# A change to a kernel

A Trainium2 kernel in Tile. Each change is traced through the code before it is run; then its result is given, and at the end why.

## The inputs

From the reference program:

~~~python
kernel_name = 'mk_conv_seq_d2_conv_nchw64_a23f2e'
~~~

The reference program's inputs, by name, type and shape:

~~~text
x: float32 [16, 64, 128, 128]
L0_conv_w1: float32 [64, 64, 20, 20]
L1_conv_gn1_w: float32 [64]
L1_conv_gn1_b: float32 [64]
L1_conv_afno_w1: float32 [2, 4, 16, 16]
L1_conv_afno_b1: float32 [2, 4, 16]
L1_conv_afno_w2: float32 [2, 4, 16, 16]
L1_conv_afno_b2: float32 [2, 4, 16]
L1_conv_gn2_w: float32 [64]
L1_conv_gn2_b: float32 [64]
L1_conv_fe_w: float32 [64, 64]
L1_conv_fe_b: float32 [64]
L1_conv_g1_w: float32 [128, 64]
L1_conv_g1_b: float32 [128]
L1_conv_bn1_g: float32 [128]
L1_conv_bn1_b: float32 [128]
L1_conv_bn1_rm: float32 [128]
L1_conv_bn1_rv: float32 [128]
L1_conv_ca_w1: float32 [8, 128]
L1_conv_ca_b1: float32 [8]
L1_conv_ca_w2: float32 [128, 8]
L1_conv_ca_b2: float32 [128]
L1_conv_g2_w: float32 [64, 128]
L1_conv_g2_b: float32 [64]
L1_conv_bn2_g: float32 [64]
L1_conv_bn2_b: float32 [64]
L1_conv_bn2_rm: float32 [64]
L1_conv_bn2_rv: float32 [64]
L1_conv_g3_w: float32 [16, 64]
L1_conv_g3_b: float32 [16]
L1_conv_shared_w: float32 [2, 64, 64]
L1_conv_shared_b: float32 [2, 64]
L1_conv_expert_w: float32 [16, 64, 64]
L1_conv_expert_b: float32 [16, 64]
~~~

## The kernel

This version passes the check below. Parts that the changes do not touch are left out, as marked.

~~~python
import math
from collections import deque
from contextlib import ExitStack
import numpy as np
import concourse.bass as bass
import concourse.tile as tile
from concourse import mybir
from concourse._compat import with_exitstack
F32 = mybir.dt.float32
AF = mybir.ActivationFunctionType
ALU = mybir.AluOpType
AX = mybir.AxisListType
PSUM = bass.MemoryType.PSUM
DRAM = bass.MemoryType.DRAM
NB, C, N = 16, 64, 128
K = 20
NM = K * K
CH = 100
MD = 32
W1 = 64
NE, TOPK = 16, 4
EPS = 1e-5
HR, KC = 52, 105
KU = KC + 2
CL = C // 2
NSL = 8
(V_FEB, V_GN2W, V_GN2B, V_G1B, V_BN1G, V_BN1B, V_BN1M, V_BN1V, V_CAB1, V_CAB2, V_G2B, V_BN2G,
 V_BN2B, V_BN2M, V_BN2V) = range(15)
V_B1, V_SHB, V_EXB = 15, 17, 19
V_N = V_EXB + NE
def blur_matrix(n):
    x = np.arange(-4, 5, dtype=np.float32)
    k = np.exp(np.float32(-0.5) * x ** 2)
    k = (k / k.sum()).astype(np.float64)
    m = np.zeros((n, n))
    for i in range(n):
        for t in range(9):
            m[i, min(max(i + t - 4, 0), n - 1)] += k[t]
    return m
def constant_tables():
    th = 2 * np.pi / N
    n, k20, m32 = np.arange(N), np.arange(K), np.arange(MD)
    mask = (np.abs(np.fft.fftfreq(N)) <= 0.25).astype(np.float64)
    blur = blur_matrix(N)
    ang = th * np.outer(n, k20)
    fwd1 = np.zeros((N, W1))
    fwd1[:, :2 * K] = np.stack([np.cos(ang), np.sin(ang)], -1).reshape(N, 2 * K)
    fwd2 = np.zeros((N, K, 2, W1))
    for k1 in range(K):
        ph = ang + th * (k1 + k20)[None, :]
        fwd2[:, k1, 0, :K] = 0.5 * (np.cos(ang) - np.sin(ph))
        fwd2[:, k1, 1, :K] = 0.5 * (-np.sin(ang) - np.cos(ph))
    fwd2[..., K:2 * K] = fwd2[..., (-k20) % K]
    e = np.exp(1j * th * np.outer(n, np.arange(K + 1)))
    e1, e2 = blur @ e, mask[:, None] * (blur @ e)
    a32 = th * np.outer(m32, n)
    inv1, inv2 = np.zeros((128, 2, N)), np.zeros((KU, N))
    for r in (0, 64):
        inv1[r:r + 32, 0], inv1[r + 32:r + 64, 0] = np.cos(a32), -np.sin(a32)
        inv1[r:r + 21, 1], inv1[r + 32:r + 52, 1] = e1.real.T, -e1.imag.T[1:]
    cj = np.where(m32 == 0, 1.0, 2.0)[:, None] / N
    inv2[:32], inv2[32:64] = cj * np.cos(a32), -cj * np.sin(a32)
    inv2[64:85], inv2[85:105] = e2.real.T, -e2.imag.T[1:]
    inv2[KC], inv2[KC + 1] = inv2[:32].sum(0), inv2[32:64].sum(0)
    c, s = np.cos(a32).sum(0), np.sin(a32).sum(0)
    bias = np.array([[c, s], [-s, c]])
    by_half = lambda t: t.reshape(-1, 2, 2, N // 2).transpose(0, 1, 3, 2).reshape(-1, 2 * N)
    inv1, bias = by_half(inv1), by_half(bias)
    fm = np.exp(-1j * th * np.outer(m32, n))
    p1, q1, p2, q2 = fm @ e1, fm @ e1.conj(), fm @ e2, fm @ e2.conj()
    spec = np.zeros((K, K, MD, MD), complex)
    f1 = np.concatenate([e1.real, e1.imag[:, 1:]], 1)
    f2 = np.concatenate([e2.real, e2.imag[:, 1:], np.ones((N, 1))], 1)
    r1, r2 = np.linalg.qr(f1, mode="r"), np.linalg.qr(f2, mode="r")
    m1, m2 = e1.mean(0), e2.mean(0)
    mean, dev = np.zeros((K, K)), np.zeros((41 * 42, K, K))
    for k2 in range(K):
        for k1 in range(K):
            spec[k2, k1] = 0.5 * (
                np.outer(p1[:, k1], p2[:, k2]) + np.outer(q1[:, k1], q2[:, k2])
                + 1j * np.outer(p1[:, k1 + 1], p2[:, k2 + 1])
                - 1j * np.outer(q1[:, k1 + 1], q2[:, k2 + 1])
            )
            mean[k2, k1] = (m1[k1] * m2[k2] + 1j * m1[k1 + 1] * m2[k2 + 1]).real
            z = np.zeros((41, 42))
            z[k1, k2] += 1
            if k1 and k2:
                z[20 + k1, 20 + k2] -= 1
            z[k1 + 1, 21 + k2] -= 1
            z[21 + k1, k2 + 1] -= 1
            z[0, 41] -= mean[k2, k1]
            dev[:, k2, k1] = (r1 @ z @ r2.T).ravel()
    k2s = np.argsort(k20 % 2, kind="stable")
    spec = spec[k2s].swapaxes(2, 3).reshape(NM, MD * MD) / N
    spec = np.stack([spec.real, spec.imag], 1)
    mean, dev = mean[k2s], dev[:, k2s]
    dev = np.triu(np.linalg.qr(dev.reshape(41 * 42, NM), mode="r")) / N
    def chunked(a):
        a = a.reshape(4, CH, -1)
        return a.transpose(1, 0, 2)
    sel = np.zeros((CH, 5, 32))
    for loc in range(5):
        sel[loc * K + k20, loc, k20] = 1
    half = np.arange(128) % 64
    grp = (half[:, None] // 8 == half[None, :] // 8) / 16.0
    e_, f_ = np.meshgrid(np.arange(NE), np.arange(NE), indexing="ij")
    pick = np.concatenate([f_ < e_, f_ == e_, np.broadcast_to(np.arange(TOPK), (NE, TOPK)),
                           64 * np.arange(NE)[:, None]], 1)
    out = {
        "fwd1": fwd1,
        "fwd2": fwd2.reshape(N, 2 * K * W1),
        "inv1": inv1,
        "inv2": inv2,
        "bias": bias,
        "spec": chunked(spec.reshape(NM, 2 * MD * MD)),
        "dev": chunked(dev.T.copy()),
        "mean": chunked(np.repeat(mean.reshape(NM, 1), C, 1)),
        "blurc": np.concatenate([blur_matrix(C).T * 2.0 ** -14] * 2),
        "sel": sel.reshape(CH, 5 * 32),
        "grp": grp,
        "pick": pick,
        "half": half[:, None],
        "ident": half[:, None] == np.arange(C)[None, :],
    }
    return {k: np.ascontiguousarray(v, dtype=np.float32) for k, v in out.items()}
@with_exitstack
def hartley_afno_moe_kernel(ctx: ExitStack, tc: tile.TileContext, a: dict, out: bass.AP):
    nc = tc.nc
    P = 128
    const = ctx.enter_context(tc.tile_pool(name="const", bufs=1))
    dram = ctx.enter_context(tc.tile_pool(name="dram", bufs=1, space=DRAM))
    def load(pool, name, shape, eng=None):
        t = pool.tile(shape, F32, name=name + "_sb", tag=name)
        src = a[name]
        if len(shape) == 3 and len(src.shape) == 2:
            src = src.rearrange("p (a b) -> p a b", b=shape[2])
        (eng or nc.sync).dma_start(t, src)
        return t
    on_modes = ExitStack()
    otp = on_modes.enter_context(tc.tile_pool(name="ot", bufs=1, side="right"))
    ot = otp.tile([CH, 4, NB * C], F32, name="ot")
    od = dram.tile([NB, K, C, K], F32, name="od")
    ond = dram.tile([NB, K, C, K], F32, name="ond")
    gs1 = const.tile([P, 2, NB], F32, name="gs1")
    o1d = dram.tile([NB, 2, C, MD * MD], F32, name="o1d")
    exd = dram.tile([NE, C, C + 1], F32, name="exd")
    with tc.tile_pool(name="modes", bufs=1) as mp:
        x2 = mp.tile([P, 2, NB, NM], F32, name="x2")
        wk = mp.tile([P, K // 2 + 1, K, C], F32, name="wk")
        gb = blur_matrix(NB)
        with tc.tile_pool(name="f_x", bufs=10) as xp, tc.tile_pool(name="f_t", bufs=2) as tp, \
                tc.tile_pool(name="f_c", bufs=1) as fc, \
                tc.tile_pool(name="f_p1", bufs=4, space=PSUM) as pp1, \
                tc.tile_pool(name="f_p2", bufs=2, space=PSUM) as pp2:
            fwd1 = load(fc, "fwd1", [P, W1], nc.gpsimd)
            fwd2 = None
            wn = fc.tile([P, K, C], F32, name="wn")
            seen = set()
            def along_columns(b, t1):
                ps = pp2.tile([P, K // 2, W1], F32, name="ps2")
                for m in range(K // 2):
                    for t in range(2):
                        for h in range(2):
                            j = 2 * (2 * m + h) + t
                            nc.tensor.matmul(ps[h * C:(h + 1) * C, m, :], lhsT=t1[:, j, :],
                                             rhs=fwd2[:, j, :], start=(t == 0), stop=(t == 1))
                pn = tp.tile([P, K // 2, K], F32, name="pn")
                nc.scalar.copy(pn, ps[:, :, K:2 * K])
                xm = tp.tile([P, K, K], F32, name="xm")
                for half, op in ((0, ALU.add), (1, ALU.subtract)):
                    to = xm[half * C:(half + 1) * C]
                    nc.vector.tensor_tensor(to[:, 0:1], ps[0:C, 0:1, 0:K], pn[0:C, 0:1], op)
                    nc.vector.tensor_tensor(to[:, 2:K:2], ps[0:C, 1:, 0:K],
                                            pn[0:C, K // 2 - 1:0:-1], op)
                    nc.vector.tensor_tensor(to[:, 1:K:2], ps[C:P, :, 0:K],
                                            pn[C:P, ::-1], op)
                xf = xm.rearrange("p a b -> p (a b)")
                for bo in range(NB):
                    g = float(gb[bo, b])
                    if g == 0.0:
                        continue
                    to = x2[:, 0, bo, :]
                    if bo in seen:
                        nc.vector.scalar_tensor_tensor(to, xf, g, to, ALU.mult, ALU.add)
                    else:
                        nc.vector.tensor_scalar(to, xf, g, None, ALU.mult)
                        seen.add(bo)
                    if not gb[bo, b + 1:].any():
                        nc.scalar.mul(x2[0:C, 1, bo], x2[C:P, 0, bo], -1.0)
                        nc.scalar.copy(x2[C:P, 1, bo], x2[0:C, 0, bo])
            behind = None
            for b in range(NB):
                t1 = tp.tile([P, 2 * K, C], F32, name="t1")
                for c0 in range(0, C, 8):
                    xt = xp.tile([P, 8, N], F32, name="xt")
                    nc.sync.dma_start(xt, a["x"][b, :, c0:c0 + 8])
                    ps = pp1.tile([P, 8, W1], F32, name="ps1")
                    for i in range(8):
                        for h in range(2):
                            cols = slice(h * 64, (h + 1) * 64)
                            nc.tensor.matmul(ps[cols, i, :], lhsT=xt[:, i, cols],
                                             rhs=fwd1, start=True, stop=True)
                    src = ps[:, :, 0:2 * K].rearrange("p c j -> p j c")
                    nc.scalar.copy(t1[:, :, c0:c0 + 8], src)
                    if c0 == 8 and behind:
                        along_columns(*behind)
                behind = (b, t1)
                fwd2 = fwd2 or load(fc, "fwd2", [P, 2 * K, W1])
                if 0 < b <= K // 2 + 1:
                    k = b - 1
                    nc.scalar.copy(wk[C:P, k, 0], wn[C:P, 0])
                    nc.scalar.copy(wk[C:P, k, 1:K], wn[C:P, K - 1:0:-1])
                if b <= K // 2:
                    nc.sync.dma_start(wk[0:C, b], a["w"][b])
                    nc.sync.dma_start(wn[C:P], a["w"][(-b) % K])
            along_columns(*behind)
        sc = on_modes.enter_context(tc.tile_pool(name="s_c", bufs=1, side="right"))
        blurc = load(sc, "blurc", [P, C])
        dev = load(sc, "dev", [CH, 4, NM])
        mean = load(sc, "mean", [CH, 4, C])
        gn1 = load(sc, "gn1", [P, 2, C])
        ident = load(sc, "ident", [P, C])
        sel = load(sc, "sel", [CH, 5, 32])
        w1 = load(sc, "w1", [P, 2, P])
        vec = load(const, "vec", [P, V_N])
        spec = load(sc, "spec", [CH, 4, 2 * MD * MD])
        exw = load(sc, "exw", [P, C, NE])
        with tc.tile_pool(name="m_o", bufs=1) as op, \
                tc.tile_pool(name="m_p", bufs=2, space=PSUM) as pp, \
                tc.tile_pool(name="m_p2", bufs=4, space=PSUM) as pp2:
            om = [op.tile([P, NB, NM // 2], F32, name=f"om{h}") for h in range(2)]
            lok, upk = (t[h * C:(h + 1) * C].rearrange("o b (k2 k1) -> o k1 k2 b", k1=K)
                        for h, t in enumerate(om))
            for k1 in range(K // 2 + 1):
                ps = pp.tile([P, K // 2, 2, NB, 2], F32, name="psm")
                for m in range(K // 2):
                    k = k1 * K + 2 * m
                    for h in range(2):
                        nc.tensor.matmul(ps[h * C:(h + 1) * C, m].rearrange("p a b q -> p (a b q)"),
                                         lhsT=wk[:, k1, 2 * m + h, :], rhs=x2[:, :, :, k:k + 2],
                                         start=True, stop=True)
                lo, up = ps[0:C, :, :, :, 0], ps[C:P, :, :, :, 1]
                nc.scalar.copy(lok[:, k1], lo[:, :, 0])
                nc.vector.tensor_copy(upk[:, k1], up[:, :, 0])
                if k1 % (K // 2):
                    nc.scalar.copy(lok[:, K - k1, 0:1], lo[:, 0:1, 1])
                    nc.scalar.copy(lok[:, K - k1, K // 2 - 1:0:-1], lo[:, 1:, 1])
                    nc.vector.tensor_copy(upk[:, K - k1, ::-1], up[:, :, 1])
            for b0 in range(0, NB, 8):
                for cc in range(2):
                    pq = [pp2.tile([CH, 8, C], F32, name="pst") for h in range(2)]
                    for i in range(8):
                        for h, (m0, m1) in ((0, (0, C)), (1, (C, CH)), (1, (0, C)), (0, (C, CH))):
                            g = slice(h * C, (h + 1) * C)
                            nc.tensor.matmul(pq[h][m0:m1, i, :],
                                             lhsT=om[h][g, b0 + i, cc * CH + m0:cc * CH + m1],
                                             rhs=blurc[g], start=True, stop=True)
                    for h in range(2):
                        dst = ot[:, 2 * h + cc, b0 * C:(b0 + 8) * C]
                        src = pq[h].rearrange("p b c -> p (b c)")
                        if h:
                            nc.scalar.copy(dst, src)
                        else:
                            nc.vector.tensor_copy(dst, src)
    s3 = ctx.enter_context(ExitStack())
    pool = lambda name, bufs, **kw: s3.enter_context(tc.tile_pool(name=name, bufs=bufs, **kw))
    kp, smp, sp = pool("k", 1), pool("small", 2), pool("spc", 2)
    v2 = load(kp, "v2", [P, 2, C])
    v2a = kp.tile([P, 2, 2, CL], F32, name="v2a")
    v2b = kp.tile([P, 2, 2, CL], F32, name="v2b")
    b2 = kp.tile([2, C], F32, name="b2t")
    for ri in range(2):
        nc.sync.dma_start(b2[ri:ri + 1], a["b2"][32 * ri:32 * ri + 1, 0:C])
    bias = load(kp, "bias", [2, 2, N])
    b2r = kp.tile([P, 2, C], F32, name="b2r")
    b2x = dram.tile([2, N, C], F32, name="b2x")
    inv1 = load(kp, "inv1", [P, 2, N])
    inv2 = load(kp, "inv2", [KU, N])
    grp = load(kp, "grp", [P, P])
    few = load(kp, "few", [P, P])
    fe2 = kp.tile([P, C], F32, name="fe2")
    shw = kp.tile([P, 2, C], F32, name="shw2")
    shd = a["shw"].rearrange("p (k o) -> p k o", k=2)
    for hf in range(2):
        rows = slice(hf * C, (hf + 1) * C)
        nc.sync.dma_start(fe2[rows], a["few"][rows, rows])
        nc.sync.dma_start(shw[rows], shd[rows, :, rows])
    g1w = load(kp, "g1w", [P, P])
    ca1 = load(kp, "ca1", [P, 8])
    ca2 = load(kp, "ca2", [8, P])
    g2w = load(kp, "g2w", [P, C])
    g3w = load(kp, "g3w", [C, NE])
    g3b = load(kp, "g3b", [P, NE])
    pick = load(kp, "pick", [NE, 2 * NE + TOPK + 1])
    half_at = load(kp, "half", [P, 1])
    ones_e = kp.tile([NE, P], F32, name="ones_e")
    nc.vector.memset(ones_e, 1.0)
    bm = kp.tile([P, CL, KC], F32, name="bm")
    nc.gpsimd.memset(bm, 0.0)
    mhalf = const.tile([P, 1], F32, name="mhalf")
    nc.vector.memset(mhalf, -0.5)
    root_e = kp.tile([P, TOPK], F32, name="root_e")
    nc.vector.memset(root_e, math.exp(0.5))
    col = lambda i, p=P: vec[0:p, i:i + 1]
    with tc.tile_pool(name="s_w", bufs=2) as sw, tc.tile_pool(name="s_o", bufs=1) as so, \
            tc.tile_pool(name="s_p1", bufs=3, space=PSUM) as pp1, \
            tc.tile_pool(name="s_p2", bufs=2, space=PSUM) as pp2, \
            tc.tile_pool(name="s_p3", bufs=2, space=PSUM) as pp3:
        ones = sc.tile([P, C], F32, name="ones")
        nc.vector.memset(ones, 1.0)
        ext = sc.tile([C, NE, C + 1], F32, name="ext")
        nc.gpsimd.tensor_copy(ext[:, :, 0:C], exw[0:C].rearrange("p o e -> p e o"))
        nc.gpsimd.tensor_copy(ext[:, :, C], vec[0:C, V_EXB:V_EXB + NE])
        nc.gpsimd.dma_start(exd.rearrange("e i o -> i e o"), ext)
        HB, HG = NB // 2, NB // 2 * 8
        QB = NB // 4
        st = sc.tile([P, QB * C], F32, name="st")
        ok = so.tile([P, QB, C, K], F32, name="ok")
        onk = so.tile([P, QB, C, K], F32, name="onk")
        nc.gpsimd.memset(onk, 0.0)
        psm = pp1.tile([P, 512], F32, name="psd")
        halves = [(slice(h * C, (h + 1) * C), slice(h * 512, (h + 1) * 512)) for h in range(2)]
        for kc in range(4):
            for g, cols in halves:
                nc.tensor.matmul(psm[g], lhsT=mean[:, kc, :], rhs=ot[:, kc, cols],
                                 start=(kc == 0), stop=(kc == 3))
        sqs = []
        for g, cols in halves:
            sq = sw.tile([CH, 4, 512], F32, name="sq")
            sqs.append(sq)
            for rc in range(4):
                ps = pp2.tile([P, 512], F32, name="psx")
                for kc in range(rc, 4):
                    nc.tensor.matmul(ps[:CH], lhsT=dev[:, kc, rc * CH:(rc + 1) * CH],
                                     rhs=ot[:, kc, cols], start=(kc == rc), stop=(kc == 3))
                nc.scalar.activation(sq[:, rc], ps[:CH], AF.Square)
        psv = pp1.tile([P, 512], F32, name="psd")
        for rc in range(4):
            for (g, cols), sq in zip(halves, sqs):
                nc.tensor.matmul(psv[g], lhsT=ones[:CH], rhs=sq[:, rc], start=(rc == 0), stop=(rc == 3))
        wc = sc.tile([P, 2, C], F32, name="wc")
        nc.scalar.copy(wc[0:C, 0], w1[0:C, 0, 0:C])
        nc.scalar.copy(wc[0:C, 1], w1[0:C, 1, 0:C])
        nc.scalar.mul(wc[C:P, 0], w1[C:P, 1, C:P], -1.0)
        nc.scalar.copy(wc[C:P, 1], w1[C:P, 0, C:P])
        b1 = sc.tile([P, 1], F32, name="b1")
        for ri in range(2):
            nc.scalar.copy(b1[ri * C:(ri + 1) * C], vec[ri * C:(ri + 1) * C, V_B1 + ri:V_B1 + ri + 1])
        grouped = lambda t: t.rearrange("p (g i) -> p g i", i=8)
        over = lambda t: t.unsqueeze(2).to_broadcast([P, HG, 8])
        small = lambda n, *shape: sc.tile([P, *shape], F32, name=n)
# ... lines 352 to 380 left out
        nc.vector.tensor_tensor(own_s[:, 1], own_s[:, 0], mc, ALU.mult)
        nc.vector.tensor_scalar(own_s[:, 1], own_s[:, 1], -1.0, gc[:, 1:2], ALU.mult, ALU.add)
        for h, (g, _) in enumerate(halves):
            for g2, _ in halves:
                nc.vector.tensor_copy(gs1[g2, :, h * HB:(h + 1) * HB], own_s[g])
        s1 = small("s1", HB, 8, 8)
        nc.vector.tensor_tensor(s1, by_b(y).unsqueeze(3).to_broadcast([P, HB, 8, 8]),
                                grouped(gn1[:, 0]).unsqueeze(1).to_broadcast([P, HB, 8, 8]), ALU.mult)
        s1 = s1.rearrange("p b g i -> p (b g i)")
        for q in range(4):
            g = slice(q * 32, (q + 1) * 32)
            i = q % 2 * QB * C
            nc.vector.tensor_scalar(st[g], s1[g, i:i + QB * C], 1.0, None, ALU.add)
        def modes(m):
            ps = pp1.tile([P, 2, QB * C], F32, name="psd")
            for i in range(2):
                ch, loc = divmod(i * K // 2 + m, 5)
                for q in range(4):
                    nc.tensor.matmul(ps[q * 32:(q + 1) * 32, i], lhsT=sel[:, loc, :],
                                     rhs=ot[:, ch, q * QB * C:(q + 1) * QB * C],
                                     start=True, stop=True)
            nc.vector.tensor_tensor(
                ok[:, :, :, 2 * m:2 * m + 2].rearrange("p b c k -> p k (b c)"), ps,
                st.unsqueeze(1).to_broadcast([P, 2, QB * C]), ALU.mult)
        def modes_out(i):
            nc.scalar.mul(onk[:, i, :, 0:K - 1], ok[:, i, :, 1:K], -1.0)
            for q in range(4):
                nc.gpsimd.dma_start(od[q * QB + i], ok[q * 32:q * 32 + K, i])
                nc.gpsimd.dma_start(ond[q * QB + i], onk[q * 32 + 1:q * 32 + 1 + K, i])
        def layer(b, n, xk, o1):
            cols = slice(n * 512, (n + 1) * 512)
            ps = pp3.tile([P, 512], F32, name="pso")
            for ri in range(2):
                nc.tensor.matmul(ps[ri * C:(ri + 1) * C], lhsT=wc[:, ri], rhs=xk[:, cols],
                                 start=True, stop=True)
            nc.scalar.activation(o1[:, cols], ps, AF.Gelu, bias=b1)
            if n:
                nc.sync.dma_start(o1d[b].rearrange("r c k -> (r c) k"), o1)
        def prepare():
            for hf in range(2):
                cs = slice(hf * CL, (hf + 1) * CL)
                nc.scalar.copy(v2a[0:C, hf], v2[0:C, :, cs])
                nc.scalar.mul(v2a[C:P, hf, 0], v2[C:P, 0, cs], -1.0)
                nc.scalar.copy(v2a[C:P, hf, 1], v2[C:P, 1, cs])
                nc.scalar.copy(v2b[:, hf, 0], v2[:, 1, cs])
                nc.scalar.mul(v2b[0:C, hf, 1], v2[0:C, 0, cs], -1.0)
                nc.scalar.copy(v2b[C:P, hf, 1], v2[C:P, 0, cs])
            ps = pp3.tile([P, 512], F32, name="pso")
            for i in range(2):
                nc.tensor.matmul(ps[:, i * C:(i + 1) * C], lhsT=bias[:, i], rhs=b2, start=True, stop=True)
            nc.scalar.copy(b2r.rearrange("p i c -> p (i c)"), ps[:, 0:2 * C])
            nc.sync.dma_start(b2x.rearrange("i n c -> n i c"), b2r)
            def folded(rows, i_b, i_g, i_b2, i_m, i_v, extra, tag):
                sc_ = kp.tile([P, 1], F32, name="bns" + tag)
                sf_ = kp.tile([P, 1], F32, name="bnf" + tag)
                s_, f_ = sc_[0:rows], sf_[0:rows]
                nc.vector.tensor_scalar(s_, col(i_v, rows), EPS, None, ALU.add)
                nc.gpsimd.tensor_tensor(s_, s_, mhalf[0:rows, 0:1], ALU.pow)
                nc.vector.tensor_tensor(s_, s_, col(i_g, rows), ALU.mult)
                nc.vector.tensor_tensor(f_, col(i_b, rows), col(i_m, rows), ALU.subtract)
                nc.vector.tensor_tensor(f_, f_, s_, ALU.mult)
                nc.vector.tensor_tensor(f_, f_, col(i_b2, rows), ALU.add)
                nc.vector.tensor_scalar(s_, s_, extra, None, ALU.mult)
                return s_, f_
# ... lines 445 to 448 left out
        for b in range(NB):
            xk = sw.tile([P, MD * MD], F32, name="xk")
            o1 = sw.tile([P, MD * MD], F32, name="o1")
            for n in range(2):
                cols = slice(n * 512, (n + 1) * 512)
                ps = pp2.tile([P, 512], F32, name="psx")
                for kc in range(4):
                    for ri in range(2):
                        nc.tensor.matmul(
                            ps[ri * C:(ri + 1) * C], lhsT=ot[:, kc, b * C:(b + 1) * C],
                            rhs=spec[:, kc, ri * 1024 + n * 512:ri * 1024 + (n + 1) * 512],
                            start=(kc == 0), stop=(kc == 3))
                nc.vector.tensor_scalar(xk[:, cols], ps, gs1[:, 0, b:b + 1], None, ALU.mult)
                if n == 0:
                    nc.vector.scalar_tensor_tensor(xk[0:C, 0:1], gs1[0:C, 1, b:b + 1], float(N),
                                                   xk[0:C, 0:1], ALU.mult, ALU.add)
                if behind:
                    layer(*behind)
# ... lines 467 to 473 left out
        layer(*behind)
    on_modes.close()
    with s3:
        up_, hpp, fp, gp, selp = (pool(n, q) for n, q in (
            ("u", 1), ("hp", 14), ("feats", 9), ("g", 7), ("selw", 2)))
        ps1 = pool("ps1", 2, space=PSUM)
        ps2 = pool("ps2", 3, space=PSUM)
        u = up_.tile([P, N, C], F32, name="u")
        nc.sync.dma_start(u[KC:KU], b2x)
        behind_a, behind_d = deque(), deque()
        def on_act(f):
            behind_a.append(f)
        def on_dve(f):
            behind_d.append(f)
            while len(behind_d) > 1:
                behind_d.popleft()()
        def done(left=1):
            while len(behind_a) > left:
                behind_a.popleft()()
        def flush():
            done(0)
            while behind_d:
                behind_d.popleft()()
        def spectrum(box):
            b = box["b"]
            s = box["s"] = sp.tile([P, MD * MD], F32, name="s")
            nc.sync.dma_start(s, o1d[b].rearrange("r c k -> (r c) k"))
            for h in range(2):
                r, i = (0, 32) if h else (64, 96)
                cs = slice(h * CL, (h + 1) * CL)
                for at, q, src in ((r, 0, od), (i, 1, od), (r + 1, 21, od), (i, 21, ond)):
                    nc.sync.dma_start(bm[at:at + K, :, 64 + q:64 + q + K], src[b, :, cs, :])
        def spectrum_f(box, q):
            ps = ps2.tile([P, 16, 2, CL], F32, name="pe")
            for i in range(16):
                j = q * 16 + i
                for h in range(2):
                    for ri, w in enumerate((v2a, v2b)):
                        p0 = h * C + ri * MD
                        nc.tensor.matmul(ps[p0:p0 + MD, i].rearrange("p r c -> p (r c)"),
                                         lhsT=box["s"][:, j * MD:(j + 1) * MD],
                                         rhs=w[:, h].rearrange("p r c -> p (r c)"),
                                         start=True, stop=True)
            def evacuate():
                bmf = bm[:, :, 0:64].rearrange("p c (r j) -> p r c j", r=2)
                nc.scalar.copy(bmf[:, :, :, q * 16:(q + 1) * 16], ps.rearrange("p i r c -> p r c i"))
                if q:
                    box["spectrum"] = True
            on_act(evacuate)
        def rows(box, q):
            if q == 0:
                if "spectrum" not in box:
                    flush()
            ps = ps2.tile([P, 2, 4, N], F32, name="pe")
            for i in range(4):
                for part, h in ((0, 0), (1, 0), (0, 1), (1, 1)):
                    k0 = C * (h ^ part)
                    rs = slice(k0, k0 + (HR if part else C))
                    cs = slice(64, KC) if part else slice(0, 64)
                    nc.tensor.matmul(ps[cs, h, i, :], lhsT=bm[rs, 4 * q + i, cs],
                                     rhs=inv1[rs, part], start=True, stop=True)
            def evacuate():
                dst = u[0:KC].rearrange("p n (h s) -> p h s n", h=2)[:, :, 4 * q:4 * q + 4, :]
                nc.scalar.copy(dst.rearrange("p h s n -> p n h s"),
                               ps[0:KC].rearrange("p h s n -> p n h s"))
                box["rows"] = q + 1
            on_act(evacuate)
        def pixels(box, t):
            if t == 0:
                if box["rows"] < 8:
                    flush()
                box["stats"] = smp.tile([P, 2 * NSL, 6], F32, name="stats")
                box["h"] = []
            ps = ps2.tile([P, 2, 512], F32, name="pe")
            for r in range(8):
                row = t * 8 + r
                nc.tensor.matmul(
                    ps[:, r // 4, r % 4 * N:(r % 4 + 1) * N],
                    lhsT=u[0:KU, 2 * row:2 * row + 2, :].rearrange("p h c -> p (h c)"),
                    rhs=inv2, start=True, stop=True)
            def evacuate():
                h = hpp.tile([P, 2, 512], F32, name="h")
                box["h"].append(h)
                nc.scalar.activation(h, ps, AF.Identity, bias=gs1[:, 1, box["b"]:box["b"] + 1])
                def statistics():
                    for p in range(2):
                        nc.vector.bn_stats(box["stats"][:, 2 * t + p, :], h[:, p])
                    if t == NSL - 1:
                        box["mv"] = smp.tile([P, 2], F32, name="mv")
                        nc.vector.bn_aggr(box["mv"], box["stats"])
                on_dve(statistics)
            on_act(evacuate)
        def norm2(box):
# ... lines 567 to 569 left out
            gmp = ps1.tile([P, 16], F32, name="pa")
            nc.tensor.matmul(gmp[:, 0:1], lhsT=grp, rhs=mv[:, 0:1], start=True, stop=True)
            w = smp.tile([P, 5], F32, name="n2")
            m, d, q, s, t = (w[:, i:i + 1] for i in range(5))
            nc.vector.tensor_copy(m, gmp[:, 0:1])
            nc.vector.tensor_tensor(d, mv[:, 0:1], m, ALU.subtract)
            nc.vector.scalar_tensor_tensor(q, d, d, mv[:, 1:2], ALU.mult, ALU.add)
            yield
            gvp = ps1.tile([P, 16], F32, name="pa")
            nc.tensor.matmul(gvp[:, 0:1], lhsT=grp, rhs=q, start=True, stop=True)
            nc.vector.tensor_scalar(s, gvp[:, 0:1], EPS, None, ALU.add)
            nc.gpsimd.tensor_tensor(s, s, mhalf[:, 0:1], ALU.pow)
            nc.vector.tensor_tensor(s, s, col(V_GN2W), ALU.mult)
# ... lines 583 to 585 left out
            fs = smp.tile([P, C], F32, name="fs")
            nc.vector.tensor_scalar(fs, fe2, s, None, ALU.mult)
            fbp = ps1.tile([P, 16], F32, name="pa")
            nc.tensor.matmul(fbp[:, 0:1], lhsT=few, rhs=t, start=True, stop=True)
            fb = smp.tile([P, 1], F32, name="fb")
            nc.scalar.activation(fb, fbp[:, 0:1], AF.Identity, bias=col(V_FEB))
            box["fs"], box["fb"] = fs, fb
            yield
        def feature(box, t):
            if t == 0:
                box["f"], box["sums"] = [], smp.tile([P, NSL], F32, name="sums")
            if len(box["h"]) <= t:
                flush()
            f = fp.tile([P, 2, 512], F32, name="f")
            box["f"].append(f)
            ps = ps2.tile([P, 2, 512], F32, name="pe")
            for half, p in ((0, 0), (1, 1), (0, 1), (1, 0)):
                rows_ = slice(half * C, (half + 1) * C)
                nc.tensor.matmul(ps[p * C:(p + 1) * C, half], lhsT=box["fs"][rows_],
                                 rhs=box["h"][t][rows_, p], start=True, stop=True)
            def activate():
                nc.scalar.activation(f, ps, AF.Gelu, bias=box["fb"],
                                     accum_out=box["sums"][:, t:t + 1])
                box["features"] = t + 1
            on_act(activate)
        def gate(box):
            if box["features"] < NSL:
                flush()
            gs = smp.tile([P, 1], F32, name="gs")
            nc.vector.tensor_reduce(gs, box["sums"], AX.X, ALU.add)
            z = ps1.tile([P, 16], F32, name="pa")
            nc.tensor.matmul(z[:, 0:1], lhsT=g1w, rhs=gs, start=True, stop=True)
            h1 = smp.tile([P, 1], F32, name="h1")
            nc.scalar.activation(h1, z[:, 0:1], AF.Gelu, bias=bn1f, scale=bn1s)
            yield
            z = ps1.tile([P, 16], F32, name="pa")
            nc.tensor.matmul(z[0:8, 0:1], lhsT=ca1, rhs=h1, start=True, stop=True)
            c1 = smp.tile([8, 1], F32, name="c1")
            nc.scalar.activation(c1, z[0:8, 0:1], AF.Gelu, bias=col(V_CAB1, 8))
            yield
            z = ps1.tile([P, 16], F32, name="pa")
            nc.tensor.matmul(z[:, 0:1], lhsT=ca2, rhs=c1, start=True, stop=True)
            th = smp.tile([P, 1], F32, name="th")
            nc.scalar.activation(th, z[:, 0:1], AF.Tanh, bias=col(V_CAB2))
            hs = smp.tile([P, 1], F32, name="hs")
            nc.vector.scalar_tensor_tensor(hs, th, 1.0, h1, ALU.add, ALU.mult)
            yield
            z = ps1.tile([P, 16], F32, name="pa")
            nc.tensor.matmul(z[0:C, 0:1], lhsT=g2w, rhs=hs, start=True, stop=True)
            h2 = smp.tile([C, NE], F32, name="h2")
            nc.scalar.activation(h2, z[0:C, 0:1].to_broadcast([C, NE]), AF.Gelu, bias=bn2f, scale=bn2s)
            yield
            z = ps1.tile([P, 16], F32, name="pa")
            nc.tensor.matmul(z[0:NE], lhsT=h2, rhs=g3w, start=True, stop=True)
            sco = smp.tile([NE, NE], F32, name="sco")
            nc.vector.tensor_tensor(sco, z[0:NE], g3b[0:NE], ALU.add)
            yield
            own = smp.tile([NE, 1], F32, name="own")
            tmp = smp.tile([NE, NE], F32, name="tmp")
# ... lines 645 to 648 left out
            rank = smp.tile([NE, 1], F32, name="rank")
            nc.vector.tensor_reduce(rank, tmp, AX.X, ALU.add)
            oh = smp.tile([NE, 2, TOPK], F32, name="oh")
# ... lines 652 to 655 left out
            z = ps1.tile([P, 16], F32, name="pa")
            nc.tensor.matmul(z[:, 0:2 * TOPK], lhsT=ones_e, rhs=oh.rearrange("p i k -> p (i k)"),
                             start=True, stop=True)
            wt = smp.tile([P, TOPK], F32, name="wt")
            nc.vector.tensor_copy(wt, z[:, 0:TOPK])
            dv = smp.tile([P, TOPK], F32, name="dv")
            nc.vector.tensor_scalar(dv, wt, wt[:, 0:1], None, ALU.subtract)
            nc.gpsimd.tensor_tensor(dv, root_e, dv, ALU.pow)
            ati = smp.tile([P, TOPK], mybir.dt.int32, name="ati")
            nc.vector.tensor_scalar(ati, z[:, TOPK:2 * TOPK], half_at, None, ALU.add)
            box["wl"] = []
            for k in range(TOPK):
                wl = selp.tile([P, C + 1], F32, name=f"wl{k}")
# ... lines 669 to 673 left out
            den = smp.tile([P, 1], F32, name="den")
            nc.vector.tensor_reduce(den, dv, AX.X, ALU.add)
            nc.vector.reciprocal(den, den)
            wt2 = smp.tile([P, TOPK], F32, name="wt2")
# ... lines 678 to 680 left out
        def expert(box, t, w, bias, share, then=None):
# ... lines 682 to 684 left out
            ps = ps2.tile([P, 2, 512], F32, name="pe")
# ... lines 686 to 689 left out
            def activate():
                g = gp.tile([P, 2, 512], F32, name="g")
                nc.scalar.activation(g, ps, AF.Gelu, bias=bias)
                def add():
                    nc.vector.scalar_tensor_tensor(h, g, share(), h, ALU.mult, ALU.add)
                    if then:
                        then()
                on_dve(add)
            on_act(activate)
        def store(box, t):
            for half in range(2):
                r0 = half * 64 + t * 8
                nc.sync.dma_start(out[box["b"], :, r0:r0 + 8, :].rearrange("c n m -> c (n m)"),
                                  box["h"][t][half * C:(half + 1) * C].rearrange("c p m -> c (p m)"))
        GROUPS = [(t, k) for shared, nk in ((True, 2), (False, TOPK)) for t0 in range(0, NSL, 2)
                  for k in (range(-nk, 0) if shared else range(nk)) for t in (t0, t0 + 1)]
        NG = len(GROUPS)
        def group(box, n):
            t, k = GROUPS[n]
            if k < 0:
                expert(box, t, shw[:, k + 2], col(V_SHB + k + 2), lambda: 0.5)
            else:
                w = box["wl"][k]
                expert(box, t, w[:, 0:C], w[:, C:C + 1], lambda: box["wt"][:, k:k + 1],
                       (lambda: store(box, t)) if k == TOPK - 1 else None)
        def step(name, make):
            def f(box, i):
                if i == 0:
                    box[name] = make(box)
                next(box[name], None)
            return f
        PIECES = (
# ... lines 722 to 741 left out
    def diagonal(blocks):
        n = sum(len(b) for b in blocks)
        m, at = np.zeros((n, n), f32), 0
        for b in blocks:
            m[at:at + len(b), at:at + len(b)] = b
            at += len(b)
        return m
    twice = lambda v: np.concatenate([v, v])
    w1, v2 = ([diagonal(w[j]) for j in range(2)] for w in (p["afno_w1"], p["afno_w2"]))
    b1, b2 = p["afno_b1"].reshape(2, C), p["afno_b2"].reshape(2, C)
    vec = np.zeros((128, V_N), f32)
    for at, v in (
        (V_B1, twice(b1[0])), (V_B1 + 1, twice(b1[1])), (V_FEB, twice(p["fe_b"])), (V_GN2W, twice(p["gn2_w"])),
        (V_GN2B, twice(p["gn2_b"])), (V_G1B, p["g1_b"]), (V_BN1G, p["bn1_g"]), (V_BN1B, p["bn1_b"]),
        (V_BN1M, p["bn1_rm"]), (V_BN1V, p["bn1_rv"]), (V_CAB1, p["ca_b1"]), (V_CAB2, p["ca_b2"]),
        (V_G2B, p["g2_b"]), (V_BN2G, p["bn2_g"]), (V_BN2B, p["bn2_b"]), (V_BN2M, p["bn2_rm"]),
        (V_BN2V, p["bn2_rv"]), (V_SHB, twice(p["shared_b"][0])), (V_SHB + 1, twice(p["shared_b"][1])),
# ... lines 759 to 762 left out
    both = np.stack([b2[0], b2[1]]), np.stack([b2[1], b2[0]])
    exw = p["expert_w"].transpose(2, 1, 0)
# ... lines 765 to 782 left out
def kernel(**inputs):
# ... lines 784 to 787 left out
    for name, v in (laid_out(inputs) | constant_tables()).items():
# ... lines 789 to 792 left out
        args[name] = nc.dram_tensor(f"in_{name}_dram", v.shape, mybir.dt.from_np(v.dtype),
                                    kind="ExternalInput").ap()
    out = nc.dram_tensor("out_0_dram", (NB, C, N, N), F32, kind="ExternalOutput").ap()
# ... lines 796 to 800 left out
~~~

## The check

Each version is built for the chip and then run in the instruction-level simulator with its race detector on. The run must end, and the outputs must be finite and agree with the reference within bounds. A version can fail by a data race, a semaphore race, a deadlock, NaN or inf, wrong values, a read of memory that it has not written, or a refusal by the build. The simulator fills memory that was never written with NaN and refuses most reads of bytes that still belong to an earlier tile. Tile gives a tile its slot at its first write; tiles of one tag take their slots in the order in which the code first writes them, while other ready work may be reordered; a deadlock over slots is found when the kernel is built. The race detector takes semaphore waits and drains, with what follows from them, as order. Queue order serves between TensorE's matmuls and transposes, except in the row-tile case below; on another engine it does not order a compute instruction's write after an earlier compute instruction's read, whatever the distance. It also counts as data races, when nothing orders them, two engines on one PSUM bank and 32-partition quadrant, reads included; two matmuls from different row tiles of one tiling mode into one bank and quadrant; and two Pool instructions in which different Q7 cores both read or both write the same 16 partitions, the cores being counted from each operand's start partition. A wait on an engine's compute instruction covers its earlier compute instructions. Most reads of SBUF or PSUM bytes last written under another tensor's name are refused, padding included.

## Change 1, to the kernel above

~~~diff
--- before.py
+++ after.py
@@ -21,7 +21,7 @@
 NE, TOPK = 16, 4
 EPS = 1e-5
 HR, KC = 52, 105
-KU = KC + 2
+MH = 33
 CL = C // 2
 NSL = 8
 (V_FEB, V_GN2W, V_GN2B, V_G1B, V_BN1G, V_BN1B, V_BN1M, V_BN1V, V_CAB1, V_CAB2, V_G2B, V_BN2G,
@@ -54,18 +54,17 @@
     e = np.exp(1j * th * np.outer(n, np.arange(K + 1)))
     e1, e2 = blur @ e, mask[:, None] * (blur @ e)
     a32 = th * np.outer(m32, n)
-    inv1, inv2 = np.zeros((128, 2, N)), np.zeros((KU, N))
+    inv1, inv2 = np.zeros((128, 2, N)), np.zeros((KC, N))
     for r in (0, 64):
         inv1[r:r + 32, 0], inv1[r + 32:r + 64, 0] = np.cos(a32), -np.sin(a32)
         inv1[r:r + 21, 1], inv1[r + 32:r + 52, 1] = e1.real.T, -e1.imag.T[1:]
     cj = np.where(m32 == 0, 1.0, 2.0)[:, None] / N
     inv2[:32], inv2[32:64] = cj * np.cos(a32), -cj * np.sin(a32)
     inv2[64:85], inv2[85:105] = e2.real.T, -e2.imag.T[1:]
-    inv2[KC], inv2[KC + 1] = inv2[:32].sum(0), inv2[32:64].sum(0)
-    c, s = np.cos(a32).sum(0), np.sin(a32).sum(0)
-    bias = np.array([[c, s], [-s, c]])
-    by_half = lambda t: t.reshape(-1, 2, 2, N // 2).transpose(0, 1, 3, 2).reshape(-1, 2 * N)
-    inv1, bias = by_half(inv1), by_half(bias)
+    kept = np.concatenate([np.arange(MH), np.arange(N - MH, N)])
+    inv2 = np.concatenate([inv2[:64], np.pad(inv2[64:, kept], ((0, 64 - KC + 64), (0, 0)))], 1)
+    inv2 = np.concatenate([inv2, inv2])
+    inv1 = inv1.reshape(128, 2, 2, 8, 2, 4).transpose(0, 1, 4, 3, 5, 2).reshape(128, 2 * N)
     fm = np.exp(-1j * th * np.outer(m32, n))
     p1, q1, p2, q2 = fm @ e1, fm @ e1.conj(), fm @ e2, fm @ e2.conj()
     spec = np.zeros((K, K, MD, MD), complex)
@@ -111,7 +110,6 @@
         "fwd2": fwd2.reshape(N, 2 * K * W1),
         "inv1": inv1,
         "inv2": inv2,
-        "bias": bias,
         "spec": chunked(spec.reshape(NM, 2 * MD * MD)),
         "dev": chunked(dev.T.copy()),
         "mean": chunked(np.repeat(mean.reshape(NM, 1), C, 1)),
@@ -187,7 +185,7 @@
                         seen.add(bo)
                     if not gb[bo, b + 1:].any():
                         nc.scalar.mul(x2[0:C, 1, bo], x2[C:P, 0, bo], -1.0)
-                        nc.scalar.copy(x2[C:P, 1, bo], x2[0:C, 0, bo])
+                        nc.vector.tensor_copy(x2[C:P, 1, bo], x2[0:C, 0, bo])
             behind = None
             for b in range(NB):
                 t1 = tp.tile([P, 2 * K, C], F32, name="t1")
@@ -223,8 +221,6 @@
         sel = load(sc, "sel", [CH, 5, 32])
         w1 = load(sc, "w1", [P, 2, P])
         vec = load(const, "vec", [P, V_N])
-        spec = load(sc, "spec", [CH, 4, 2 * MD * MD])
-        exw = load(sc, "exw", [P, C, NE])
         with tc.tile_pool(name="m_o", bufs=1) as op, \
                 tc.tile_pool(name="m_p", bufs=2, space=PSUM) as pp, \
                 tc.tile_pool(name="m_p2", bufs=4, space=PSUM) as pp2:
@@ -240,12 +236,13 @@
                                          lhsT=wk[:, k1, 2 * m + h, :], rhs=x2[:, :, :, k:k + 2],
                                          start=True, stop=True)
                 lo, up = ps[0:C, :, :, :, 0], ps[C:P, :, :, :, 1]
-                nc.scalar.copy(lok[:, k1], lo[:, :, 0])
-                nc.vector.tensor_copy(upk[:, k1], up[:, :, 0])
+                copy = nc.vector.tensor_copy if k1 % 2 else nc.scalar.copy
+                copy(lok[:, k1], lo[:, :, 0])
+                copy(upk[:, k1], up[:, :, 0])
                 if k1 % (K // 2):
-                    nc.scalar.copy(lok[:, K - k1, 0:1], lo[:, 0:1, 1])
-                    nc.scalar.copy(lok[:, K - k1, K // 2 - 1:0:-1], lo[:, 1:, 1])
-                    nc.vector.tensor_copy(upk[:, K - k1, ::-1], up[:, :, 1])
+                    copy(lok[:, K - k1, 0:1], lo[:, 0:1, 1])
+                    copy(lok[:, K - k1, K // 2 - 1:0:-1], lo[:, 1:, 1])
+                    copy(upk[:, K - k1, ::-1], up[:, :, 1])
             for b0 in range(0, NB, 8):
                 for cc in range(2):
                     pq = [pp2.tile([CH, 8, C], F32, name="pst") for h in range(2)]
@@ -262,20 +259,21 @@
                             nc.scalar.copy(dst, src)
                         else:
                             nc.vector.tensor_copy(dst, src)
+    sc2 = on_modes.enter_context(tc.tile_pool(name="s_c2", bufs=1, side="right"))
+    spec = load(sc2, "spec", [CH, 4, 2 * MD * MD])
+    exw = load(sc2, "exw", [P, C, NE])
     s3 = ctx.enter_context(ExitStack())
     pool = lambda name, bufs, **kw: s3.enter_context(tc.tile_pool(name=name, bufs=bufs, **kw))
     kp, smp, sp = pool("k", 1), pool("small", 2), pool("spc", 2)
     v2 = load(kp, "v2", [P, 2, C])
     v2a = kp.tile([P, 2, 2, CL], F32, name="v2a")
     v2b = kp.tile([P, 2, 2, CL], F32, name="v2b")
-    b2 = kp.tile([2, C], F32, name="b2t")
-    for ri in range(2):
-        nc.sync.dma_start(b2[ri:ri + 1], a["b2"][32 * ri:32 * ri + 1, 0:C])
-    bias = load(kp, "bias", [2, 2, N])
-    b2r = kp.tile([P, 2, C], F32, name="b2r")
-    b2x = dram.tile([2, N, C], F32, name="b2x")
+    b2 = kp.tile([P, 2, CL], F32, name="b2t")
+    b2d = a["b2"].rearrange("p (r c) -> p r c", r=2)
+    for hf in range(2):
+        nc.sync.dma_start(b2[hf * C:(hf + 1) * C], b2d[:, :, hf * CL:(hf + 1) * CL])
     inv1 = load(kp, "inv1", [P, 2, N])
-    inv2 = load(kp, "inv2", [KU, N])
+    inv2 = load(kp, "inv2", [P, N + 2 * MH])
     grp = load(kp, "grp", [P, P])
     few = load(kp, "few", [P, P])
     fe2 = kp.tile([P, C], F32, name="fe2")
@@ -295,7 +293,7 @@
     half_at = load(kp, "half", [P, 1])
     ones_e = kp.tile([NE, P], F32, name="ones_e")
     nc.vector.memset(ones_e, 1.0)
-    bm = kp.tile([P, CL, KC], F32, name="bm")
+    bm = kp.tile([P, CL, 2 * C], F32, name="bm")
     nc.gpsimd.memset(bm, 0.0)
     mhalf = const.tile([P, 1], F32, name="mhalf")
     nc.vector.memset(mhalf, -0.5)
@@ -425,11 +423,8 @@
                 nc.scalar.copy(v2b[:, hf, 0], v2[:, 1, cs])
                 nc.scalar.mul(v2b[0:C, hf, 1], v2[0:C, 0, cs], -1.0)
                 nc.scalar.copy(v2b[C:P, hf, 1], v2[C:P, 0, cs])
-            ps = pp3.tile([P, 512], F32, name="pso")
-            for i in range(2):
-                nc.tensor.matmul(ps[:, i * C:(i + 1) * C], lhsT=bias[:, i], rhs=b2, start=True, stop=True)
-            nc.scalar.copy(b2r.rearrange("p i c -> p (i c)"), ps[:, 0:2 * C])
-            nc.sync.dma_start(b2x.rearrange("i n c -> n i c"), b2r)
+            for r0 in (32, 96):
+                nc.scalar.mul(b2[r0:r0 + 32, 1], b2[r0:r0 + 32, 1], -1.0)
             def folded(rows, i_b, i_g, i_b2, i_m, i_v, extra, tag):
                 sc_ = kp.tile([P, 1], F32, name="bns" + tag)
                 sf_ = kp.tile([P, 1], F32, name="bnf" + tag)
@@ -479,7 +474,6 @@
         ps1 = pool("ps1", 2, space=PSUM)
         ps2 = pool("ps2", 3, space=PSUM)
         u = up_.tile([P, N, C], F32, name="u")
-        nc.sync.dma_start(u[KC:KU], b2x)
         behind_a, behind_d = deque(), deque()
         def on_act(f):
             behind_a.append(f)
@@ -499,7 +493,7 @@
             s = box["s"] = sp.tile([P, MD * MD], F32, name="s")
             nc.sync.dma_start(s, o1d[b].rearrange("r c k -> (r c) k"))
             for h in range(2):
-                r, i = (0, 32) if h else (64, 96)
+                r, i = (64, 96) if h else (0, 32)
                 cs = slice(h * CL, (h + 1) * CL)
                 for at, q, src in ((r, 0, od), (i, 1, od), (r + 1, 21, od), (i, 21, ond)):
                     nc.sync.dma_start(bm[at:at + K, :, 64 + q:64 + q + K], src[b, :, cs, :])
@@ -516,7 +510,11 @@
                                          start=True, stop=True)
             def evacuate():
                 bmf = bm[:, :, 0:64].rearrange("p c (r j) -> p r c j", r=2)
-                nc.scalar.copy(bmf[:, :, :, q * 16:(q + 1) * 16], ps.rearrange("p i r c -> p r c i"))
+                for i in (0, 8):
+                    j = q * 16 + i
+                    nc.vector.tensor_tensor(bmf[:, :, :, j:j + 8],
+                                            ps[:, i:i + 8].rearrange("p i r c -> p r c i"),
+                                            b2.unsqueeze(3).to_broadcast([P, 2, CL, 8]), ALU.add)
                 if q:
                     box["spectrum"] = True
             on_act(evacuate)
@@ -524,18 +522,18 @@
             if q == 0:
                 if "spectrum" not in box:
                     flush()
-            ps = ps2.tile([P, 2, 4, N], F32, name="pe")
+            ps = ps2.tile([P, 2, 4, 2, C], F32, name="pe")
             for i in range(4):
-                for part, h in ((0, 0), (1, 0), (0, 1), (1, 1)):
-                    k0 = C * (h ^ part)
-                    rs = slice(k0, k0 + (HR if part else C))
-                    cs = slice(64, KC) if part else slice(0, 64)
-                    nc.tensor.matmul(ps[cs, h, i, :], lhsT=bm[rs, 4 * q + i, cs],
-                                     rhs=inv1[rs, part], start=True, stop=True)
+                for part in range(2):
+                    for h, p in ((0, 0), (1, 1), (1, 0), (0, 1)):
+                        rs = slice(h * C, h * C + (HR if part else C))
+                        nc.tensor.matmul(ps[p * C:(p + 1) * C, h, i, part, :],
+                                         lhsT=bm[rs, 4 * q + i, part * C:(part + 1) * C],
+                                         rhs=inv1[rs, part, p * C:(p + 1) * C], start=True, stop=True)
             def evacuate():
-                dst = u[0:KC].rearrange("p n (h s) -> p h s n", h=2)[:, :, 4 * q:4 * q + 4, :]
+                dst = u.rearrange("p n (h s) -> p h s n", h=2)[:, :, 4 * q:4 * q + 4, :]
                 nc.scalar.copy(dst.rearrange("p h s n -> p n h s"),
-                               ps[0:KC].rearrange("p h s n -> p n h s"))
+                               ps.rearrange("p h s a n -> p (a n) h s"))
                 box["rows"] = q + 1
             on_act(evacuate)
         def pixels(box, t):
@@ -545,12 +543,20 @@
                 box["stats"] = smp.tile([P, 2 * NSL, 6], F32, name="stats")
                 box["h"] = []
             ps = ps2.tile([P, 2, 512], F32, name="pe")
-            for r in range(8):
-                row = t * 8 + r
-                nc.tensor.matmul(
-                    ps[:, r // 4, r % 4 * N:(r % 4 + 1) * N],
-                    lhsT=u[0:KU, 2 * row:2 * row + 2, :].rearrange("p h c -> p (h c)"),
-                    rhs=inv2, start=True, stop=True)
+            quadrants = ((0, 0), (1, 1), (0, 1), (1, 0))
+            for r in range(4):
+                n = 2 * (4 * t + r)
+                for p, half in quadrants:
+                    k = slice(p * C, (p + 1) * C)
+                    nc.tensor.matmul(ps[half * C:(half + 1) * C, p, r * N:(r + 1) * N],
+                                     lhsT=u[k, n + half, :], rhs=inv2[k, 0:N], start=True, stop=False)
+                for p, half in quadrants:
+                    k = slice(p * C, (p + 1) * C)
+                    to = ps[half * C:(half + 1) * C, p, r * N:(r + 1) * N]
+                    nc.tensor.matmul(bass.AP(to.tensor, to.offset, [to.ap[0], (N - MH, 2), (1, MH)]),
+                                     lhsT=u[k, C + n + half, :],
+                                     rhs=inv2[k, N:].rearrange("k (a n) -> k a n", a=2),
+                                     start=False, stop=True)
             def evacuate():
                 h = hpp.tile([P, 2, 512], F32, name="h")
                 box["h"].append(h)
~~~

### Trace

1. Hunks in order.
- `KU` becomes `MH = 33`.
- Tables: `inv2` becomes [128, 194]; `inv1` columns are permuted; `bias` is dropped.
- One `x2` copy moves from ScalarE to VectorE.
- `spec` and `exw` move from `sc` to a new right-side pool `s_c2`.
- `psm` evacuations alternate engines by `k1`.
- `b2` becomes [128, 2, 32]; `b2r` and `b2x` go; `bm` grows to [128, 32, 128].
- `prepare` negates part of `b2` in place.
- The DMA into `u[KC:KU]` goes.
- The `spectrum` row bases swap with `h`.
- The `spectrum_f` evacuation becomes VectorE adds from PSUM.
- `rows`: new tile [P,2,4,2,C], 64x64 tiled matmuls.
- `pixels`: two-matmul accumulation groups, four tiles per `r`.

2. Tables. `kept` has 66 entries. `inv2[64:, kept]` is [41, 66], padded by 64-105+64 = 23 rows to 64. Concatenation gives [64, 194], doubled to [128, 194], which matches `[P, N + 2*MH]`. The mask `|f| <= 0.25` is non-zero at n = 0..32 and 96..127. `kept` covers 0..32 and 95..127, so nothing non-zero is dropped. The output pattern `(N-MH, 2), (1, MH)` gives offsets 0..32 and 95..127, the same columns.

3. `inv1` permutation. Row n is split as [a2, b8, c2, d4], so n = 64a + 8b + 4c + d. The new column is c*64 + b*8 + d*2 + a. In `rows`, p = c, and the `u` column is part*64 + 8b + 2d + a. In `pixels`, `n = 2*(4t + r)`, so n + half = 8t + 2r + half, giving b = t, d = r, a = half. The image row is 64*half + 8t + 4p + r. `store` writes rows `half*64 + t*8` onward from `h[t][half]` in order (p, r, m), which is the same row. Checks: t=0, r=0, p=1, half=0 gives row 4; t=7, r=3, p=1, half=1 gives 127. The mapping is consistent.

4. Early hunks. The `x2` copy has one SBUF input, and it reads what VectorE wrote just before; Tile supplies that wait. Putting all `psm` copies for one `k1` on one engine removes a sharing of the bank. `s_c2` opens after `modes` closes, and `spec` and `exw` are first read in the `s_w` block, so the load precedes the read. Their total space in that phase is unchanged.

5. `b2`. The source `a["b2"]` must be [64, 128]. The old code indexed row 32 and columns `0:C`, and `both` stacks (b0, b1) and (b1, b0), which fits. Its final layout is in the left-out part of `laid_out`, as is the rest of `prepare`. Both halves are written by DMA before the ScalarE negation on partitions 32..63 and 96..127, which are legal quadrant starts. In the VectorE add, one input is PSUM and one is SBUF, with a partition dimension plus three free dimensions. `ps[:, 0:8]` is 8*64 = 512 floats, one bank. The operands are legal.

6. Space. `bm` grows from 13440 to 16384 bytes. `inv2` grows from 512 to 776. `b2r` (512) and `bias` (1024) go, and `b2` stays at 256. Net growth is about 1.7 KiB. The total cannot be formed from the printed lines.

7. `bm` and `rows`. Columns 105..127 are set by `memset(bm, 0.0)` and never rewritten, so part 1 produces zeros in `u` rows 41..63. These meet the zero padding of `inv2`. Part 1 for channel half h now reads rows `h*C..h*C+52`, and `spectrum` now writes half h at bases (64, 96) for h=1 and (0, 32) for h=0, so they agree.
The PSUM tile holds 2*4*2*64 = 1024 floats, with bank = h. The row tile is also h (`rs` starts at h*64). Each bank therefore receives one row tile only, as in the unchanged `feature` (row tile `half`, bank `half`). Every matmul has `start=True, stop=True`, so no accumulation can be broken. All 128 partitions and 1024 columns are written, so `u` is wholly written under its own name after q = 0..7, and the removed DMA rows are covered. K = 52 and K = 64 for one h share row base and bank, where queue order serves.

8. `pixels`, bank conflicts. The output is `ps[half*C.., p, ...]` with operands at partitions `p*C`. Bank p sees only row tile p, and the two halves occupy different quadrants. No cross-row-tile conflict arises.

9. `pixels`, accumulation bits. Can one group's start clear another open group's bits? The Trainium skill, "PSUM — Partial Sum Buffer", states that a first matmul clears the bits of the whole bank on the quadrants it writes, and no others.
- r=0: the starts hit (bank 0, quadrants 0-1), (bank 1, quadrants 2-3), (bank 0, quadrants 2-3) and (bank 1, quadrants 0-1). These are four disjoint regions, each setting columns 0..127.
- The four `start=False` matmuls then add on columns 0..32 and 95..127, where the bits are set.
- r=1: the starts clear the bits of r=0, whose groups are already closed. Matmuls complete in program order and the data stays. Columns 128..255 are written and then accumulated on 128..160 and 223..255.
- r=3: columns 384..511, with the last run 479..511 inside the bank.
The groups never interleave within a bank and quadrant.

10. The hand-built output pattern keeps `to.ap[0]` as dimension 0, and its later steps 95 and 1 stay within the row. The moving operand is [64, 2, 33], 66 columns, with the same shape. The skill's restriction on odd-length runs concerns narrow transposes; this output is fp32. Whether Tile tracks a raw `bass.AP` to the tile is not visible. Its bytes are a subset of those the first matmul writes, and it keeps `to.tensor`.

11. Bias arithmetic. The old code added a constant bias through summed tables: row 0 = c*b0 - s*b1 and row 1 = s*b0 + c*b1, against the sums of the cos rows and the -sin rows.
- New code, columns r=0: partitions 0..31 (against cos) add b0, and partitions 32..63 (against -sin) add b1, giving c*b0 - s*b1.
- Columns r=1: partitions 0..31 add b1, and partitions 32..63 add -b0 after the negation, giving c*b1 + s*b0.
This matches if `a["b2"]` holds (b0, b1) on rows 0..31 and (b1, b0) on rows 32..63. The old reads of row 0 as b0 and row 32 as b1 support that layout.

12. Ordering of the moved evacuation. The adds are still emitted through `on_act`, at the same point in program order. The write of `bm` after the previous image's `rows` reads is a cross-engine dependency on one tile, which Tile guards with a semaphore. The `pe` slot is now released by VectorE. Deferred `behind_d` work needs `g` and `h` tiles that ScalarE has already produced, and `pe` tiles are still first written in code order, so no cycle shows in the printed lines.

13. Weighing. Indices, banks, bits and bias signs all close. The riskiest new access is the `start=False` matmul through `bass.AP` in `pixels`. It is closed by the preceding `start=True` loop over `quadrants`, which sets those bits in four disjoint bank and quadrant regions. Residual risks are the builder's handling of the raw pattern and 1.7 KiB of added SBUF. The forecast is a pass.

Verdict before the run: it passes the check (chance of passing: 77 in 100).

### Result

The version passed the check.

## Why change 1 passed

A near version failed with a data race:

~~~text
PsumBankConflict: PSUM bank conflict (core 0): PE WRITE(pe_5183) and the earlier PE WRITE(pe_5183) both use PSUM bank 4, partitions 0-31, and nothing orders them: the earlier instruction is PE instruction #3601 and engine PE is only synchronized with PE instructions through #3600. PSUM collision: two Tensor Engine matmuls from different row tiles (stationary operands at SBUF partitions 0 and 64, tiling mode 64x64) write the same PSUM bank quadrant (partitions 0-63 and 0-63) without ordering. The PE array runs different row tiles of one tiling mode concurrently; on trn2 this is NRT error 1004 (PSUM_COLLISION) at 4 or more fp32 columns per matmul and silently wrong sums at 1-2 columns.
[cut]
~~~

From that version to this one:

~~~diff
--- before.py
+++ after.py
@@ -494,5 +494,5 @@
             nc.sync.dma_start(s, o1d[b].rearrange("r c k -> (r c) k"))
             for h in range(2):
-                r, i = (0, 32) if h else (64, 96)
+                r, i = (64, 96) if h else (0, 32)
                 cs = slice(h * CL, (h + 1) * CL)
                 for at, q, src in ((r, 0, od), (i, 1, od), (r + 1, 21, od), (i, 21, ond)):
@@ -527,6 +527,5 @@
                 for part in range(2):
                     for h, p in ((0, 0), (1, 1), (1, 0), (0, 1)):
-                        k0 = C * (h ^ part)
-                        rs = slice(k0, k0 + (HR if part else C))
+                        rs = slice(h * C, h * C + (HR if part else C))
                         nc.tensor.matmul(ps[p * C:(p + 1) * C, h, i, part, :],
                                          lhsT=bm[rs, 4 * q + i, part * C:(part + 1) * C],
~~~

The weakest place is the new tiling in `rows`. The tile `[P, 2, 4, 2, C]` holds 1024 floats, and `h` selects one 512-float bank. With `rs = slice(h * C, h * C + (HR if part else C))`, both parts read the row tile at partition 64*h, so each bank receives one row tile only. The swap to `(64, 96) if h else (0, 32)` in `spectrum` puts the part 1 data on those rows.

The near version kept `k0 = C * (h ^ part)`. For h = 0, part 0 reads partition 0 and part 1 reads partition 64, both writing bank h on partitions `p * C` onward. The message matches: stationary operands at partitions 0 and 64, mode 64x64, both writing partitions 0-63; likely the part 0 and part 1 matmuls of one h at p = 0. The rule is in the message and in the Trainium skill, "PSUM — Partial Sum Buffer": different row tiles of one tiling mode must not write one bank and quadrant unordered. In the original kernel the same `k0` line was safe because `cs` sent part 0 to partitions 0..63 and part 1 to 64..104, different quadrants. The pass is a simulator result; the chip was not run.

The trace in hindsight. Step 7 decided it: "Each bank therefore receives one row tile only", which the near version's conflict confirms as the real risk. A rounding slip in step 6, repeated in step 13: the byte counts listed there give a net growth of 1672 bytes, about 1.6 KiB and not 1.7. Step 13 ranked the `bass.AP` matmul in `pixels` as riskiest; the near version failed in `rows` instead. Steps 5 and 11 rested on the left-out layout of `a["b2"]`, step 10 on unseen handling of the raw pattern, and step 12 on the left-out `PIECES` schedule. The pass settles these for the build and simulator: bias layout and signs, the raw pattern, the added SBUF and the absence of a slot cycle.

To carry over. When a change gives matmuls new PSUM output partitions or banks, tabulate for each matmul its operand start partition against its output bank and quadrant. An operand slice kept from the old code can then send two row tiles into one bank and quadrant.
